# Mixture-of-experts phase: halve the token block size and rework the hidden-activation and transpose buffering around it

A Trainium2 kernel in raw Bass, reviewed for correctness before it was run.

## The reference

~~~python
import numpy as np
import jax
import jax.numpy as jnp
def _softmax(x, axis=-1):
    return jax.nn.softmax(x, axis=axis)
def _gelu(x):
    return jax.nn.gelu(x, approximate=True)
def _silu(x):
    return jax.nn.silu(x)
def _sigmoid(x):
    return jax.nn.sigmoid(x)
def _layernorm(x, axis=-1, eps=1e-05):
    m = jnp.mean(x, axis=axis, keepdims=True)
    v = jnp.var(x, axis=axis, keepdims=True)
    return (x - m) / jnp.sqrt(v + eps)
def _scatter_add(tgt, idx, src, axis=0):
    return tgt.at[idx].add(src)
def _segment_sum(src, seg, n):
    return jax.ops.segment_sum(src, seg, n)
kernel_name = 'mk_xattn_seq_d1_seqx_r4_6f484b'
def setup_inputs(seed: int=0):
    np.random.seed(seed)
    _w = jnp.asarray
    def _rec_inputs():
        import jax
        import jax.numpy as jnp
        _rk = jax.random.key(seed)
        x = -0.0002928 + 1 * jax.random.normal(jax.random.fold_in(_rk, 1), (16, 256, 256), jnp.float32)
        _lenS = 256 - jax.random.randint(jax.random.fold_in(_rk, 7), (16,), 0, max(1, 256 // 4) + 1, jnp.int32)
        _lenS2 = 256 - jax.random.randint(jax.random.fold_in(_rk, 8), (16,), 0, max(1, 256 // 4) + 1, jnp.int32)
        _ctx_1024P = jax.random.normal(jax.random.fold_in(_rk, 11), (16, 16, 256), jnp.float32)
        _ctx_1024c = jax.random.dirichlet(jax.random.fold_in(_rk, 511), 0.3 * jnp.ones((16,), jnp.float32), (16, 256))
        _ctx_1024t = jnp.einsum('bsk,bkd->bsd', _ctx_1024c, _ctx_1024P)
        _ctx_1024t = _ctx_1024t * jax.lax.rsqrt(jnp.mean(jnp.square(_ctx_1024t)) + 1e-12) * 0.953939
        ctx_1024 = -1.39393e-06 + 0.999914 * (_ctx_1024t + 0.3 * jax.random.normal(jax.random.fold_in(_rk, 611), (16, 256, 256), jnp.float32))
        return (x, ctx_1024)
    x, ctx_1024 = _rec_inputs()
    def _L0_xattn_setup():
        import jax, jax.numpy as jnp
        import numpy as np
        B, S, SE, D, H, FF, E, K = (2, 512, 512, 256, 16, 1024, 8, 2)
        HD = D // H
        def _layernorm(x, g, b):
            m = x.mean(-1, keepdims=True)
            v = ((x - m) ** 2).mean(-1, keepdims=True)
            return (x - m) / jnp.sqrt(v + 1e-05) * g + b
        def _attn(q_in, k_in, v_in, wq, bq, wk, bk, wv, bv, wo, bo, causal):
            Bq, Sq, Dm = q_in.shape
            Sk = k_in.shape[1]
            Q = (q_in @ wq + bq).reshape(Bq, Sq, H, HD)
            Kp = (k_in @ wk + bk).reshape(Bq, Sk, H, HD)
            V = (v_in @ wv + bv).reshape(Bq, Sk, H, HD)
            scores = jnp.einsum('bqhd,bkhd->bhqk', Q, Kp) / jnp.sqrt(jnp.float32(HD))
            if causal:
                mask = jnp.tril(jnp.ones((Sq, Sk), bool))
                scores = jnp.where(mask, scores, -jnp.inf)
            a = jax.nn.softmax(scores, axis=-1)
            o = jnp.einsum('bhqk,bkhd->bqhd', a, V).reshape(Bq, Sq, Dm)
            return o @ wo + bo
        def _moe(x, rw, rb, w1, b1, w2, b2):
            T = x.shape[0] * x.shape[1]
            xf = x.reshape(T, D)
            router_weights = jax.nn.softmax(xf @ rw + rb, axis=-1)
            topw, topi = jax.lax.top_k(router_weights, K)
            topw = jax.nn.softmax(topw, axis=-1)
            combine = jnp.zeros((T, E), xf.dtype).at[jnp.arange(T)[:, None], topi].add(topw)
            h = jax.nn.gelu(jnp.einsum('td,edf->etf', xf, w1) + b1[:, None, :], approximate=False)
            eo = jnp.einsum('etf,efd->etd', h, w2) + b2[:, None, :]
            out = jnp.einsum('etd,te->td', eo, combine)
            return out.reshape(x.shape)
        key = jax.random.key(seed)
        ks = jax.random.split(key, 32)
        w = lambda k, shape: jax.random.normal(k, shape, jnp.float32) * 0.02
        inp = {'x': jax.random.normal(ks[0], (B, S, D), jnp.float32), 'encoder_output': jax.random.normal(ks[1], (B, SE, D), jnp.float32), 'sa_wq': w(ks[2], (D, D)), 'sa_bq': jnp.zeros((D,), jnp.float32), 'sa_wk': w(ks[3], (D, D)), 'sa_bk': jnp.zeros((D,), jnp.float32), 'sa_wv': w(ks[4], (D, D)), 'sa_bv': jnp.zeros((D,), jnp.float32), 'sa_wo': w(ks[5], (D, D)), 'sa_bo': jnp.zeros((D,), jnp.float32), 'ca_wq': w(ks[6], (D, D)), 'ca_bq': jnp.zeros((D,), jnp.float32), 'ca_wk': w(ks[7], (D, D)), 'ca_bk': jnp.zeros((D,), jnp.float32), 'ca_wv': w(ks[8], (D, D)), 'ca_bv': jnp.zeros((D,), jnp.float32), 'ca_wo': w(ks[9], (D, D)), 'ca_bo': jnp.zeros((D,), jnp.float32), 'ln1_g': jnp.ones((D,), jnp.float32), 'ln1_b': jnp.zeros((D,), jnp.float32), 'ln2_g': jnp.ones((D,), jnp.float32), 'ln2_b': jnp.zeros((D,), jnp.float32), 'ln3_g': jnp.ones((D,), jnp.float32), 'ln3_b': jnp.zeros((D,), jnp.float32), 'router_w': w(ks[10], (D, E)), 'router_b': jnp.zeros((E,), jnp.float32), 'e_w1': w(ks[11], (E, D, FF)), 'e_b1': jnp.zeros((E, FF), jnp.float32), 'e_w2': w(ks[12], (E, FF, D)), 'e_b2': jnp.zeros((E, D), jnp.float32)}
        return inp
    _L0_xattn_all = _L0_xattn_setup()
    _L0_xattn_in = {k: v for k, v in _L0_xattn_all.items() if k in ('sa_wq', 'sa_bq', 'sa_wk', 'sa_bk', 'sa_wv', 'sa_bv', 'sa_wo', 'sa_bo', 'ca_wq', 'ca_bq', 'ca_wk', 'ca_bk', 'ca_wv', 'ca_bv', 'ca_wo', 'ca_bo', 'ln1_g', 'ln1_b', 'ln2_g', 'ln2_b', 'ln3_g', 'ln3_b', 'router_w', 'router_b', 'e_w1', 'e_b1', 'e_w2', 'e_b2')}
    del _L0_xattn_all
    return {'x': x, 'ctx_1024': ctx_1024, 'L0_xattn_sa_wq': _L0_xattn_in['sa_wq'], 'L0_xattn_sa_bq': _L0_xattn_in['sa_bq'], 'L0_xattn_sa_wk': _L0_xattn_in['sa_wk'], 'L0_xattn_sa_bk': _L0_xattn_in['sa_bk'], 'L0_xattn_sa_wv': _L0_xattn_in['sa_wv'], 'L0_xattn_sa_bv': _L0_xattn_in['sa_bv'], 'L0_xattn_sa_wo': _L0_xattn_in['sa_wo'], 'L0_xattn_sa_bo': _L0_xattn_in['sa_bo'], 'L0_xattn_ca_wq': _L0_xattn_in['ca_wq'], 'L0_xattn_ca_bq': _L0_xattn_in['ca_bq'], 'L0_xattn_ca_wk': _L0_xattn_in['ca_wk'], 'L0_xattn_ca_bk': _L0_xattn_in['ca_bk'], 'L0_xattn_ca_wv': _L0_xattn_in['ca_wv'], 'L0_xattn_ca_bv': _L0_xattn_in['ca_bv'], 'L0_xattn_ca_wo': _L0_xattn_in['ca_wo'], 'L0_xattn_ca_bo': _L0_xattn_in['ca_bo'], 'L0_xattn_ln1_g': _L0_xattn_in['ln1_g'], 'L0_xattn_ln1_b': _L0_xattn_in['ln1_b'], 'L0_xattn_ln2_g': _L0_xattn_in['ln2_g'], 'L0_xattn_ln2_b': _L0_xattn_in['ln2_b'], 'L0_xattn_ln3_g': _L0_xattn_in['ln3_g'], 'L0_xattn_ln3_b': _L0_xattn_in['ln3_b'], 'L0_xattn_router_w': _L0_xattn_in['router_w'], 'L0_xattn_router_b': _L0_xattn_in['router_b'], 'L0_xattn_e_w1': _L0_xattn_in['e_w1'], 'L0_xattn_e_b1': _L0_xattn_in['e_b1'], 'L0_xattn_e_w2': _L0_xattn_in['e_w2'], 'L0_xattn_e_b2': _L0_xattn_in['e_b2']}
def reference(x, ctx_1024, L0_xattn_sa_wq, L0_xattn_sa_bq, L0_xattn_sa_wk, L0_xattn_sa_bk, L0_xattn_sa_wv, L0_xattn_sa_bv, L0_xattn_sa_wo, L0_xattn_sa_bo, L0_xattn_ca_wq, L0_xattn_ca_bq, L0_xattn_ca_wk, L0_xattn_ca_bk, L0_xattn_ca_wv, L0_xattn_ca_bv, L0_xattn_ca_wo, L0_xattn_ca_bo, L0_xattn_ln1_g, L0_xattn_ln1_b, L0_xattn_ln2_g, L0_xattn_ln2_b, L0_xattn_ln3_g, L0_xattn_ln3_b, L0_xattn_router_w, L0_xattn_router_b, L0_xattn_e_w1, L0_xattn_e_b1, L0_xattn_e_w2, L0_xattn_e_b2):
    import jax
    import jax.numpy as jnp
    def _L0_xattn_ref(x, encoder_output, sa_wq, sa_bq, sa_wk, sa_bk, sa_wv, sa_bv, sa_wo, sa_bo, ca_wq, ca_bq, ca_wk, ca_bk, ca_wv, ca_bv, ca_wo, ca_bo, ln1_g, ln1_b, ln2_g, ln2_b, ln3_g, ln3_b, router_w, router_b, e_w1, e_b1, e_w2, e_b2):
        import jax, jax.numpy as jnp
        import numpy as np
        B, S, SE, D, H, FF, E, K = (2, 512, 512, 256, 16, 1024, 8, 2)
        HD = D // H
        def _layernorm(x, g, b):
            m = x.mean(-1, keepdims=True)
            v = ((x - m) ** 2).mean(-1, keepdims=True)
            return (x - m) / jnp.sqrt(v + 1e-05) * g + b
        def _attn(q_in, k_in, v_in, wq, bq, wk, bk, wv, bv, wo, bo, causal):
            Bq, Sq, Dm = q_in.shape
            Sk = k_in.shape[1]
            Q = (q_in @ wq + bq).reshape(Bq, Sq, H, HD)
            Kp = (k_in @ wk + bk).reshape(Bq, Sk, H, HD)
            V = (v_in @ wv + bv).reshape(Bq, Sk, H, HD)
            scores = jnp.einsum('bqhd,bkhd->bhqk', Q, Kp) / jnp.sqrt(jnp.float32(HD))
            if causal:
                mask = jnp.tril(jnp.ones((Sq, Sk), bool))
                scores = jnp.where(mask, scores, -jnp.inf)
            a = jax.nn.softmax(scores, axis=-1)
            o = jnp.einsum('bhqk,bkhd->bqhd', a, V).reshape(Bq, Sq, Dm)
            return o @ wo + bo
        def _moe(x, rw, rb, w1, b1, w2, b2):
            T = x.shape[0] * x.shape[1]
            xf = x.reshape(T, D)
            router_weights = jax.nn.softmax(xf @ rw + rb, axis=-1)
            topw, topi = jax.lax.top_k(router_weights, K)
            topw = jax.nn.softmax(topw, axis=-1)
            combine = jnp.zeros((T, E), xf.dtype).at[jnp.arange(T)[:, None], topi].add(topw)
            h = jax.nn.gelu(jnp.einsum('td,edf->etf', xf, w1) + b1[:, None, :], approximate=False)
            eo = jnp.einsum('etf,efd->etd', h, w2) + b2[:, None, :]
            out = jnp.einsum('etd,te->td', eo, combine)
            return out.reshape(x.shape)
        x = _layernorm(x + _attn(x, x, x, sa_wq, sa_bq, sa_wk, sa_bk, sa_wv, sa_bv, sa_wo, sa_bo, True), ln1_g, ln1_b)
        x = _layernorm(x + _attn(x, encoder_output, encoder_output, ca_wq, ca_bq, ca_wk, ca_bk, ca_wv, ca_bv, ca_wo, ca_bo, False), ln2_g, ln2_b)
        x = _layernorm(x + _moe(x, router_w, router_b, e_w1, e_b1, e_w2, e_b2), ln3_g, ln3_b)
        return x
    x = _L0_xattn_ref(x, ctx_1024, L0_xattn_sa_wq, L0_xattn_sa_bq, L0_xattn_sa_wk, L0_xattn_sa_bk, L0_xattn_sa_wv, L0_xattn_sa_bv, L0_xattn_sa_wo, L0_xattn_sa_bo, L0_xattn_ca_wq, L0_xattn_ca_bq, L0_xattn_ca_wk, L0_xattn_ca_bk, L0_xattn_ca_wv, L0_xattn_ca_bv, L0_xattn_ca_wo, L0_xattn_ca_bo, L0_xattn_ln1_g, L0_xattn_ln1_b, L0_xattn_ln2_g, L0_xattn_ln2_b, L0_xattn_ln3_g, L0_xattn_ln3_b, L0_xattn_router_w, L0_xattn_router_b, L0_xattn_e_w1, L0_xattn_e_b1, L0_xattn_e_w2, L0_xattn_e_b2)
    return x
_drawn_inputs = setup_inputs
def setup_inputs(seed=0):
    import zlib
    import numpy as np
    out = dict(_drawn_inputs(seed))
    spreads = {'L0_xattn_sa_bq': (0.0, 0.8),
     'L0_xattn_sa_bk': (0.0, 0.8),
     'L0_xattn_sa_bv': (0.0, 0.1),
     'L0_xattn_sa_bo': (0.0, 0.1),
     'L0_xattn_ca_bq': (0.0, 0.8),
     'L0_xattn_ca_bk': (0.0, 0.8),
     'L0_xattn_ca_bv': (0.0, 0.1),
     'L0_xattn_ca_bo': (0.0, 0.1),
     'L0_xattn_ln1_g': (1.0, 0.2),
     'L0_xattn_ln1_b': (0.0, 0.1),
     'L0_xattn_ln2_g': (1.0, 0.2),
     'L0_xattn_ln2_b': (0.0, 0.1),
     'L0_xattn_ln3_g': (1.0, 0.2),
     'L0_xattn_ln3_b': (0.0, 0.1),
     'L0_xattn_router_b': (0.0, 0.1),
     'L0_xattn_e_b1': (0.0, 0.341),
     'L0_xattn_e_b2': (0.0, 0.1)}
    factors = {'L0_xattn_sa_wq': 8.0,
     'L0_xattn_sa_wk': 8.0,
     'L0_xattn_sa_wv': 3.009,
     'L0_xattn_ca_wq': 8.0,
     'L0_xattn_ca_wk': 8.0}
    for name, (base, spread) in spreads.items():
        noise = np.random.default_rng([zlib.crc32(name.encode()), seed]).standard_normal(out[name].shape)
        drawn = base * np.exp(spread * noise) if base else spread * noise
        out[name] = jnp.asarray(drawn.astype(out[name].dtype))
    for name, factor in factors.items():
        out[name] = (out[name] * factor).astype(out[name].dtype)
    return out
~~~

## The kernel before

This version passed the check below.

Parts that the change does not touch are left out, as marked.

~~~python
import concourse.bass as bass
from concourse import mybir
from contextlib import ExitStack
F32 = mybir.dt.float32
F32R = mybir.dt.float32r
BF16 = mybir.dt.bfloat16
I32 = mybir.dt.int32
ALU = mybir.AluOpType
ACT = mybir.ActivationFunctionType
AX = mybir.AxisListType
P = 128
B, S, D, H = 16, 256, 256, 16
HD = D // H
ST = S // P
DC = D // P
HC = P // HD
G = 4
GH = H // G
VW = 32
ITEMS = 2 * B
PARTS = 3
MROW = P - 1
SCALE = float(HD) ** -0.5
MASKED = -1.0e30
EPS = 1e-5
E, FF, K = 8, 1024, 2
T = B * S
NT = T // P
BLK = 512
BT = BLK // P
FJ = FF // P
NBLK = (T * K + E * (BLK - 1)) // BLK
LOGB = BLK.bit_length() - 1
NH = NBLK * BT
LAG = 2
WCOLS = DC * FF + FJ * D
def affine(i, times, plus):
    return plus if i is None else i * times + plus
class Item:
    def __init__(self, i, pair, parity, cross):
        self.i, self.pair, self.parity, self.cross = i, pair, parity, cross
    def of_parity(self, per, extra=0):
        return affine(self.i, per, per * self.pair + extra)
    def of_cross(self, per, extra=0):
        return self.of_parity(per, extra - per * B // 2)
    @property
    def batch(self):
        return affine(self.i, 2, 2 * self.pair + self.parity - (B if self.cross else 0))
    def exists(self):
        return self.i is not None or 0 <= 2 * self.pair + self.parity < ITEMS
    def is_number(self, n):
        return self.i is None and 2 * self.pair + self.parity == n
class Cycle:
    def __init__(self, i, pair, parity, cross=None):
        self.i, self.pair, self.parity, self.cross = i, pair, parity, cross
    def is_number(self, n):
# ... lines 57 to 79 left out
def attention_program(nc, x, ctxt, sa, ca, ln1, ln2, router, tables, out):
    stack = ExitStack()
    with stack:
        def sb(name, shape, dt=F32):
            return stack.enter_context(nc.sbuf_tensor(name, shape, dt))
        def sem(name):
            return stack.enter_context(nc.semaphore(name))
        def two(make, name, *a):
            return [make(f"{name}{k}", *a) for k in range(2)]
        x1 = nc.dram_tensor("x1_scratch", (B, P, ST, D), F32, kind="Internal").ap()
        bounce = nc.dram_tensor("qk_bounce", (2, 2, 2, HD, HC * DC * S), F32, kind="Internal").ap()
# ... lines 91 to 142 left out
        def bank(name):
            return stack.enter_context(nc.psum_tensor(name, [P, 512], F32))
        s_bank = [bank("s_bank0"), bank("s_bank1")]
        t_bank = [bank("t_bank0"), bank("t_bank1")]
        av_bank = bank("av_bank")
        misc = [bank("misc0"), bank("misc1"), bank("misc2")]
        ld_w, w_split, w_halved = [sem(f"ld_w{k}") for k in range(4)], sem("w_split"), sem("w_halved")
        ld_qk_bias, ld_rows, const_made = sem("ld_qk_bias"), sem("ld_rows"), sem("const_made")
# ... lines 151 to 164 left out
        dve_max, dve_joined, dve_inv = sem("dve_max"), sem("dve_joined"), sem("dve_inv")
        dve_tr, dve_ot, dve_y = sem("dve_tr"), sem("dve_ot"), sem("dve_y")
        dve_stats, dve_mean = sem("dve_stats"), sem("dve_mean")
        pool_res, pool_eps, pool_rstd = sem("pool_res"), sem("pool_eps"), sem("pool_rstd")
# ... lines 169 to 182 left out
        def _(eng):
# ... lines 184 to 194 left out
            def cycle(c):
# ... lines 196 to 224 left out
                if now.exists():
                    wait(eng, dve_y, c.count(1, -2, 1))
                    eng.dma_start(x_res[j][:, :, :], x1[now.batch] if now.cross else
                                  x[now.batch].rearrange("(t p) d -> p t d", p=P)).then_inc(ld_r[j], 16)
# ... lines 229 to 325 left out
        def _(eng):
            a = nc.scalar
            def halve(k):
                n = names[k]
                eng.wait_ge(ld_w[staging[k]], 16 * landing[k])
                for i in range(DC):
                    if n[1] in "qk":
                        last = a.activation(w_hi[n][:, i:i + 1, :].rearrange("p a (c g d) -> p a c g d", c=DC, d=HD)[:, 0],
                                            by_head(staged[k][:, i:i + 1, :], n)[:, 0], ACT.Copy)
                    else:
                        last = a.activation(w_hi[n][:, i, :], staged[k][:, i, :], ACT.Copy)
                last.then_inc(w_halved, 1)
            halve(0)
            halve(1)
            def cycle(c):
# ... lines 341 to 346 left out
                def from_values(n, g):
                    eng.wait_ge(pe_av, c.count(G, n, g + 1))
                    wait(eng, pe_tr, c.count(2, n - 1, 1 + g // 2))
                    a.activation(heads_t[g][:, :], av_bank[:, 0:S], ACT.Copy).then_inc(act_av, 1)
                def minus_max(half, n):
                    eng.wait_ge(pe_mt, c.count(2, n, 1 + half))
                    it = c.item(n)
                    if not (it.is_number(0) or it.is_number(1)):
                        eng.wait_ge(m_placed[half][it.parity], it.of_parity(16))
                    a.activation(m_neg[half][it.parity][:, :], misc[0][0:H // 2, 0:S], ACT.Copy, scale=-1.0).then_inc(act_m, 1)
                def project(q, bk, ready, done):
                    w = "c" if proj.cross else "s"
# ... lines 359 to 362 left out
                    for i in range(DC):
                        last = a.activation(proj_hi[q][:, i, :], misc[bk][:, i * S:(i + 1) * S], ACT.Identity,
                                            bias=qk_bias[w + q][:, i:i + 1])
                    last.then_inc(done, 1)
                for h in range(H):
                    if now.exists():
# ... lines 369 to 372 left out
                        pr = probs[h // GH % 2][:, h % GH].rearrange("p a s -> p (a s)")
                        a.activation(pr[:, 0:cols], t_bank[h % 2][:, 0:cols], ACT.Exp, scale=SCALE).then_inc(act_exp, 1)
                    if h == 0 and proj.exists():
                        eng.wait_ge(pe_xt, c.count(1, 2, 1))
                        wait(eng, pe_v, c.count(1, 0, 1))
                        a.activation(xt_hi[p][:, :, :], misc[1][:, :].rearrange("p (c t) -> p c t", c=DC), ACT.Copy).then_inc(act_xt, 1)
                    if h in (2, 3) and proj.is_number(0):
                        halve(h)
                    if h == 1 and proj.exists() and proj.cross:
                        eng.wait_ge(pe_ct, c.count(1, 2 - B, 1))
                        a.activation(ct_hi[p][:, :, :], misc[2][:, :].rearrange("p (c t) -> p c t", c=DC), ACT.Copy).then_inc(act_ct, 1)
                    if h == 1 and done.exists():
                        eng.wait_ge(pool_shift, c.count(1, -2, 1))
# ... lines 386 to 401 left out
                    if h == 8 and done.exists() and done.cross:
                        eng.wait_ge(pe_x2t, c.count(1, -2 - B, 1))
                        a.activation(x2t[:, :, :], misc[0][:, :].rearrange("p (c t) -> p c t", c=DC), ACT.Copy).then_inc(act_x2t, 1)
                    if h == 9 and fin.exists():
                        eng.wait_ge(pe_ot, c.count(1, -1, 1))
                        wait(eng, pe_wo, c.count(1, -2, 1))
                        a.activation(ot_hi[:, :, :], misc[1][:, :].rearrange("p (c t) -> p c t", c=DC), ACT.Copy).then_inc(act_ot, 1)
                    if h == 10 and done.exists() and done.cross:
                        eng.wait_ge(pe_lt, c.count(1, -2 - B, 1))
                        a.activation(logits_t[:, :], misc[0][0:E, 0:S], ACT.Identity, bias=rb_sb[:, 0:1]).then_inc(act_lt, 1)
                    if h == 11 and now.exists():
                        from_values(0, 1)
                    if h == 12 and smax.exists():
                        minus_max(0, 1)
                    if h == 12 and done.exists() and done.cross:
                        eng.wait_ge(pe_lg, c.count(1, -2 - B, 1))
                        a.activation(tables.lg[:, bass.ds(done.batch * ST, ST), :],
                                     misc[0][:, S:S + ST * E].rearrange("p (t e) -> p t e", e=E), ACT.Copy).then_inc(act_lg, 1)
                    if h == 15 and now.exists():
                        from_values(0, 2)
            run_cycles(eng, cycle)
        @block.vector
        def _(eng):
# ... lines 425 to 440 left out
            def cycle(c):
# ... lines 442 to 470 left out
                for h in range(H):
# ... lines 472 to 485 left out
                    if h == 1 and proj.exists():
                        eng.wait_ge(act_xt, c.count(1, 2, 1))
                        wait(eng, pe_v, c.count(1, 0, 1))
                        v.tensor_tensor(xt_lo[p][:, :, :], misc[1][:, :].rearrange("p (c t) -> p c t", c=DC),
                                        xt_hi[p][:, :, :].bitcast(F32), ALU.subtract).then_inc(dve_xt, 1)
                    if h == 2 and proj.exists() and proj.cross:
                        eng.wait_ge(act_ct, c.count(1, 2 - B, 1))
                        v.tensor_tensor(ct_lo[p][:, :, :], misc[2][:, :].rearrange("p (c t) -> p c t", c=DC),
                                        ct_hi[p][:, :, :].bitcast(F32), ALU.subtract).then_inc(dve_ct, 1)
                    if h == 5 and proj.exists():
                        low_part("q", 1, act_q, dve_q)
# ... lines 497 to 509 left out
                    if h == 10 and fin.exists():
                        eng.wait_ge(act_ot, c.count(1, -1, 1))
                        wait(eng, pe_wo, c.count(1, -2, 1))
                        v.tensor_tensor(ot_lo[:, :, :], misc[1][:, :].rearrange("p (c t) -> p c t", c=DC),
                                        ot_hi[:, :, :].bitcast(F32), ALU.subtract).then_inc(dve_ot, 1)
                    if h == 11 and smax.exists():
                        if smax.is_number(0):
# ... lines 517 to 525 left out
                    if fin.exists():
                        k = fin.parity
                        if h == 13:
# ... lines 529 to 531 left out
                            v.tensor_tensor(y[k][:, :, :], misc[1][:, :].rearrange("p (t d) -> p t d", t=ST),
                                            x_res[k][:, :, :], ALU.add).then_inc(dve_y, 1)
                        if h == 14:
                            eng.wait_ge(dve_y, c.count(1, -1, 1))
                            for t in range(ST):
                                last = v.bn_stats(stats[:, t, :], y[k][:, t, :])
# ... lines 538 to 548 left out
        def _(eng):
# ... lines 550 to 556 left out
            def cycle(c):
# ... lines 558 to 593 left out
                for h in range(H):
# ... lines 595 to 628 left out
                    if h == 0 and proj.exists():
                        eng.wait_ge(ld_x[p], proj.of_parity(16, 16))
                        wait(eng, dve_y, c.count(1, -2, 1))
                        for i in range(DC):
                            for t in range(ST):
# ... lines 634 to 688 left out
                    if h == 8 and fin.exists():
                        eng.wait_ge(dve_tr, c.count(2, -1, 2))
                        wait(eng, dve_q, c.count(1, 2, 1))
                        wait(eng, dve_y, c.count(1, -2, 1))
                        for i in range(DC):
                            for t in range(ST):
# ... lines 695 to 714 left out
                    if h == 9 and done.exists() and done.cross:
                        eng.wait_ge(act_x2t, c.count(1, -2 - B, 1))
                        for i in range(DC):
                            last = pe.matmul(misc[0][0:E, 0:S], rw_sb[:, i, :], x2t[:, i, :], start=(i == 0), stop=(i == DC - 1))
                        last.then_inc(pe_lt, 1)
                    if h == 11 and done.exists() and done.cross:
                        eng.wait_ge(act_lt, c.count(1, -2 - B, 1))
                        for t in range(ST):
                            last = pe.matmul(misc[0][:, S + t * E:S + (t + 1) * E], logits_t[:, t * P:(t + 1) * P],
                                             ident[0:E, 0:E], start=True, stop=True)
                        last.then_inc(pe_lg, 1)
# ... lines 726 to 747 left out
class Tables:
# ... lines 749 to 761 left out
    def fill(self, g, eng, chain):
        g.memset(self.ones[:, :], 1.0)
        g.memset(self.tri_f[:, :], 0.0).then_inc(chain, 1)
        g.iota(self.blk_at[:, :, :], [[BLK, NBLK], [0, E]], base=0, channel_multiplier=0, allow_small_or_imprecise_dtypes=True)
        g.iota(self.rank_w[:, :], [[-1, E]], base=E, channel_multiplier=0, allow_small_or_imprecise_dtypes=True)
        g.iota(self.lane[:, :], [[1, P]], base=0, channel_multiplier=0, allow_small_or_imprecise_dtypes=True)
# ... lines 768 to 776 left out
def moe_program(nc, x2, tables, b1, w1, w2, b2, g3, b3, out):
    by_token = nc.dram_tensor("by_token", (T * K + NBLK * BLK, D), F32, kind="Internal").ap()
    b1_cols = nc.dram_tensor("b1_cols", (P, E, FJ), F32, kind="Internal").ap()
    outer = ExitStack()
    with outer:
        def keep(name, shape, dt=F32):
            return outer.enter_context(nc.sbuf_tensor(name, shape, dt))
# ... lines 784 to 789 left out
        ld_w1 = [outer.enter_context(nc.semaphore(f"m_ldw1{k}")) for k in range(2)]
        ld_w2 = [outer.enter_context(nc.semaphore(f"m_ldw2{k}")) for k in range(2)]
        x2_back = outer.enter_context(nc.semaphore("x2_back"))
# ... lines 793 to 802 left out
def route(nc, b1, tables, weight, expert_of, from_row, to_row, b1_cols, load_w1, load_w2):
    stack = ExitStack()
    with stack:
        def sb(name, shape, dt=F32):
            return stack.enter_context(nc.sbuf_tensor(name, shape, dt))
        def sem(name):
            return stack.enter_context(nc.semaphore(name))
# ... lines 810 to 847 left out
        def bank(name):
            return stack.enter_context(nc.psum_tensor(name, [P, 512], F32))
        b1_bank, prefix_bank, total_bank, found_bank = bank("b1_bank"), bank("prefix_bank"), bank("total_bank"), bank("found_bank")
        ld = sem("r_ld")
        centred, exped, both_done, counted, known = (sem(f"r_{n}") for n in ("cen", "exp", "both", "cnt", "known"))
# ... lines 853 to 856 left out
        CH = 4
        CW = K * NT // CH
# ... lines 859 to 879 left out
        def _(eng):
            a = nc.scalar
            eng.wait_ge(b1t_done, 1)
            a.activation(b1_turned[:, :], b1_bank[:, 0:E * FJ], ACT.Copy).then_inc(b1t_out, 1)
            eng.wait_ge(centred, 1)
            a.activation(prob[:, :, :], prob[:, :, :], ACT.Exp).then_inc(exped, 1)
# ... lines 886 to 892 left out
        def _(eng):
            pe = nc.tensor
            eng.wait_ge(ld, 16)
            pe.transpose(b1_bank[:, 0:E * FJ], b1_rows[:, :], tables.ident[0:E * FJ, 0:E * FJ]).then_inc(b1t_done, 1)
            eng.wait_ge(both_done, 1)
            every = both[:, :, :].rearrange("p n e -> p (n e)")
            pe.matmul(prefix_bank[:, 0:NT * E], tables.tri[:, :], every, start=True, stop=True)
            pe.matmul(total_bank[:, 0:NT * E], tables.ones[:, :], every, start=True, stop=True).then_inc(counted, 1)
            for c in range(CH):
                eng.wait_ge(numbered, c + 1)
                eng.wait_ge(parted, c + 1)
                for n in range(c * CW, (c + 1) * CW):
                    last = pe.matmul(found_bank[:, 0:2 * NH], at_lane[:, n, :], what[:, n, :, :].rearrange("p a h -> p (a h)"),
                                     start=(n == 0), stop=(n == K * NT - 1))
            last.then_inc(inverted, 1)
        @block.vector
        def _(eng):
# ... lines 910 to 917 left out
            then(v.tensor_reduce(mx[:, :], lg[:, :, :], axis=AX.X, op=ALU.max))
            v.tensor_tensor(prob[:, :, :], lg[:, :, :], mx[:, :].unsqueeze(2).to_broadcast(wide), ALU.subtract).then_inc(centred, 1)
            eng.wait_ge(exped, 1)
            then(v.tensor_reduce(sm[:, :], prob[:, :, :], axis=AX.X, op=ALU.add))
# ... lines 922 to 934 left out
            v.tensor_tensor(both[:, :, :], chosen[:, 0], chosen[:, 1], ALU.add).then_inc(both_done, 1)
            v.tensor_tensor(weight[1][:, :], top[1][:, :], top[0][:, :], ALU.subtract).then_inc(gap_c, 1)
            eng.wait_ge(counted, 1)
            then(v.tensor_copy(totals[:, :, :].rearrange("p n e -> p (n e)"), total_bank[:, 0:NT * E]))
            at, step = totals, 1
            n = 0
            while step < NT:
                to = scan[n % 2]
                v.tensor_copy(to[:, 0:step, :], at[:, 0:step, :])
                then(v.tensor_tensor(to[:, step:NT, :], at[:, step:NT, :], at[:, 0:NT - step, :], ALU.add))
                at, step, n = to, step * 2, n + 1
            then(v.tensor_scalar(cap_i[:, :], at[:, NT - 1, :], float(BLK - 1), None, ALU.add))
            then(v.tensor_scalar(cap_i[:, :], cap_i[:, :], LOGB, LOGB, ALU.logical_shift_right, ALU.logical_shift_left))
            then(v.tensor_copy(cap[:, :], cap_i[:, :]))
            end, step, m = cap, 1, 0
            while step < E:
                to = ends[m % 2]
                v.tensor_copy(to[:, 0:step], end[:, 0:step])
                then(v.tensor_tensor(to[:, step:E], end[:, step:E], end[:, 0:E - step], ALU.add))
                end, step, m = to, step * 2, m + 1
            then(v.tensor_tensor(past[:, :, :], tables.blk_at[:, :, :], end[0:1, :].unsqueeze(1).to_broadcast([1, NBLK, E]), ALU.is_ge))
            then(v.tensor_reduce(count_f[:, :], past[:, :, :], axis=AX.X, op=ALU.add))
            v.tensor_scalar(expert_of[:, :], count_f[:, :], float(E - 1), None, ALU.min).then_inc(known, 1)
            then(v.tensor_tensor(starts[:, :], end[:, :], cap[:, :], ALU.subtract))
            then(v.tensor_tensor(place[:, :, :], at[:, :, :], totals[:, :, :], ALU.subtract))
            then(v.tensor_tensor(place[:, :, :].rearrange("p n e -> p (n e)"), prefix_bank[:, 0:NT * E],
                                 place[:, :, :].rearrange("p n e -> p (n e)"), ALU.add))
# ... lines 962 to 1014 left out
    end = (NBLK - 2) // 2
    for n in range(-2, 2):
        body(Turn(None, n // 2, n % 2))
    with eng.Fori(0, end - 1) as i:
        body(Turn(i, 1, 0))
        body(Turn(i, 1, 1))
    for n in range(2 * end, NBLK + 1):
        body(Turn(None, n // 2, n % 2))
def experts(nc, x2, x2_sb, x2_back, w_raw, ld_w1, ld_w2, load_w1, load_w2, b2, expert_of, ident,
            from_row, to_row, by_token, b1_cols):
    stack = ExitStack()
    with stack:
        def sb(name, shape, dt=F32):
            return stack.enter_context(nc.sbuf_tensor(name, shape, dt))
        def sem(name):
            return stack.enter_context(nc.semaphore(name))
        def two(make, name, *a):
            return [make(f"{name}{k}", *a) for k in range(2)]
        HS = 4
        PIECE = WCOLS // FJ
        wh = two(sb, "wh", [P, WCOLS], F32R)
        wl = two(sb, "wl", [P, WCOLS], F32R)
        x_rows = two(sb, "x_rows", [P, BT, D])
        xh = two(sb, "xh", [P, DC, BLK], F32R)
        xl = two(sb, "xl", [P, DC, BLK], F32R)
        b1_sb = two(sb, "b1_sb", [P, FJ])
        b2_sb = two(sb, "b2_sb", [P, D])
        h = [sb(f"h{k}", [P, BLK]) for k in range(2)]
        hh = [sb(f"hh{k}", [P, BLK], F32R) for k in range(HS)]
        hl = [sb(f"hl{k}", [P, BLK], F32R) for k in range(HS)]
        y_rows = sb("y_rows", [P, BT, D])
        from_now = two(sb, "from_now", [P, BT], I32)
        to_now = sb("to_now", [P, BT], I32)
        carrier = sb("carrier", [P, 1], I32)
        def bank(name):
            return stack.enter_context(nc.psum_tensor(name, [P, 512], F32))
        h_bank = [bank(f"h_bank{k}") for k in range(2)]
        y_bank = [[bank(f"y_bank{k}{n}") for n in range(BT // 2)] for k in range(2)]
        x_bank = [bank(f"x_bank{k}") for k in range(DC)]
        ld_x, ld_b1, ld_b2 = two(sem, "m_ldx"), two(sem, "m_ldb1"), two(sem, "m_ldb2")
        y_stored, from_copied, to_copied = sem("m_stored"), sem("m_from"), sem("m_to")
        pe_x, pe_h, pe_y = sem("m_pe_x"), sem("m_pe_h"), sem("m_pe_y")
        act_w, act_x, act_h = sem("m_act_w"), sem("m_act_x"), sem("m_act_h")
        dve_w, dve_x, dve_hh, dve_hl, dve_y = (sem(f"m_dve_{n}") for n in ("w", "x", "hh", "hl", "y"))
        block = stack.enter_context(nc.Block())
        def piece(t, k):
            return t[:, k * PIECE:(k + 1) * PIECE]
        @block.sync
        def _(eng):
            def expert(b):
                return eng.value_load(expert_of[0:1, bass.ds(b.number, 1)], min_val=0, max_val=E - 1)
            def cycle(c):
                far, near, now = (c.block(n) for n in (2, 1, 0))
                if near.exists():
                    e = expert(near)
                    wait(eng, act_h, c.count(FJ, 0, 0))
                    eng.dma_start(b1_sb[near.parity][:, :], b1_cols[:, e, :]).then_inc(ld_b1[near.parity], 16)
                if now.exists():
                    e = expert(now)
                    wait(eng, dve_y, c.count(1, -1, 0))
                    eng.dma_start(b2_sb[now.parity][:, :], b2[e].partition_broadcast(P)).then_inc(ld_b2[now.parity], 16)
                if now.is_number(0):
                    for q in range(4):
                        eng.dma_start(x2_sb[:, q * NT // 4:(q + 1) * NT // 4, :].rearrange("p (b t) d -> p b t d", t=ST),
                                      x2[q * B // 4:(q + 1) * B // 4].rearrange("b p t d -> p b t d")).then_inc(x2_back, 16)
                if far.exists() and not far.is_number(0):
                    e = expert(far)
                    wait(eng, dve_w, c.count(FJ, 1, FJ // 2))
                    load_w1(eng, e, far.parity)
                    wait(eng, dve_w, c.count(FJ, 1, FJ))
                    load_w2(eng, e, far.parity)
            run_blocks(eng, cycle)
        @block.gpsimd
        def _(eng):
            g = nc.gpsimd
            def cycle(c):
                far, was = c.block(2), c.block(-1)
                if was.exists():
                    wait(eng, y_stored, c.count(16 * BT, -1, 0))
                    g.tensor_copy(to_now[:, :], to_row[:, bass.ds(was.number * BT, BT)]).then_inc(to_copied, 1)
                    eng.wait_ge(dve_y, c.count(1, -1, 1))
                    eng.wait_ge(to_copied, c.count(1, -1, 1))
                    g.tensor_tensor(carrier[:, :], to_row[:, 0:1], to_row[:, 1:2], ALU.add)
                    for t in range(BT):
                        g.indirect_dma_start(by_token, bass.IndirectOffsetOnAxis(ap=to_now[:, t:t + 1], axis=0),
                                             y_rows[:, t, :], None, bounds_check=T * K + NBLK * BLK - 1).then_inc(y_stored, 16)
                if far.exists():
                    wait(eng, ld_x[far.parity], far.of_parity(16 * BT))
                    g.tensor_copy(from_now[far.parity][:, :], from_row[:, bass.ds(far.number * BT, BT)]).then_inc(from_copied, 1)
                    wait(eng, pe_x, c.count(1, 0, 1))
                    eng.wait_ge(from_copied, c.count(1, 2, 1))
                    g.tensor_tensor(carrier[:, :], from_row[:, 0:1], from_row[:, 1:2], ALU.add)
                    for t in range(BT):
                        g.indirect_dma_start(x_rows[far.parity][:, t, :], None, x2.rearrange("b p t d -> (b p t) d"),
                                             bass.IndirectOffsetOnAxis(ap=from_now[far.parity][:, t:t + 1], axis=0),
                                             bounds_check=T - 1).then_inc(ld_x[far.parity], 16)
            run_blocks(eng, cycle)
            eng.wait_ge(y_stored, 16 * BT * NBLK)
        @block.scalar
        def _(eng):
            a = nc.scalar
            def cycle(c):
                near, now = c.block(1), c.block(0)
                j2 = c.parity
                for j in range(FJ):
                    if now.exists():
                        if j == 0:
                            eng.wait_ge(ld_b1[j2], now.of_parity(16, 16))
                        eng.wait_ge(pe_h, c.count(FJ, 0, j + 1))
                        wait(eng, dve_hl, c.count(FJ, 0, j - 1))
                        a.activation(h[j % 2][:, :], h_bank[j % 2][:, :], ACT.Gelu,
                                     bias=b1_sb[j2][:, j:j + 1]).then_inc(act_h, 1)
                    if near.exists():
                        if j == 0:
                            eng.wait_ge(ld_w1[near.parity], near.of_parity(16, 16))
                            wait(eng, pe_h, c.count(FJ, 0, 0))
                        if j == FJ // 2:
                            eng.wait_ge(ld_w2[near.parity], near.of_parity(16, 16))
                            wait(eng, pe_y, c.count(FJ, 0, 0))
                        a.activation(piece(wh[near.parity], j), piece(w_raw, j), ACT.Copy).then_inc(act_w, 1)
                        if j == 3:
                            eng.wait_ge(pe_x, c.count(1, 1, 1))
                            for k in range(DC):
                                last = a.activation(xh[near.parity][:, k, :], x_bank[k][:, :], ACT.Copy)
                            last.then_inc(act_x, 1)
            run_blocks(eng, cycle)
        @block.vector
        def _(eng):
            v = nc.vector
            def cycle(c):
                near, now, was = c.block(1), c.block(0), c.block(-1)
                for j in range(FJ):
                    if j == LAG and was.exists():
                        eng.wait_ge(pe_y, c.count(FJ, -1, FJ))
                        eng.wait_ge(ld_b2[was.parity], was.of_parity(16, 16))
                        wait(eng, y_stored, c.count(16 * BT, -1, 0))
                        for n in range(BT // 2):
                            last = v.tensor_tensor(y_rows[:, 2 * n:2 * n + 2, :],
                                                   y_bank[was.parity][n][:, :].rearrange("p (t d) -> p t d", d=D),
                                                   b2_sb[was.parity][:, :].unsqueeze(1).to_broadcast([P, 2, D]), ALU.add)
                        last.then_inc(dve_y, 1)
                    if now.exists():
                        eng.wait_ge(act_h, c.count(FJ, 0, j + 1))
                        wait(eng, pe_y, c.count(FJ, 0, j + 1 - HS))
                        v.tensor_copy(hh[j % HS][:, :], h[j % 2][:, :]).then_inc(dve_hh, 1)
                        eng.wait_ge(dve_hh, c.count(FJ, 0, j + 1))
                        v.tensor_tensor(hl[j % HS][:, :], h[j % 2][:, :], hh[j % HS][:, :].bitcast(F32),
                                        ALU.subtract).then_inc(dve_hl, 1)
                    if near.exists():
                        wait(eng, pe_h if j < FJ // 2 else pe_y, c.count(FJ, 0, 0))
                        eng.wait_ge(act_w, c.count(FJ, 1, j + 1))
                        v.tensor_tensor(piece(wl[near.parity], j), piece(w_raw, j), piece(wh[near.parity], j).bitcast(F32),
                                        ALU.subtract).then_inc(dve_w, 1)
                        if j == 3:
                            eng.wait_ge(act_x, c.count(1, 1, 1))
                            for k in range(DC):
                                last = v.tensor_tensor(xl[near.parity][:, k, :], x_bank[k][:, :],
                                                       xh[near.parity][:, k, :].bitcast(F32), ALU.subtract)
                            last.then_inc(dve_x, 1)
            run_blocks(eng, cycle)
        @block.tensor
        def _(eng):
            pe = nc.tensor
            def second(c, back, m):
                b = c.block(-back)
                w = [t[b.parity][:, DC * FF + m * D:DC * FF + (m + 1) * D] for t in (wh, wl)]
                eng.wait_ge(dve_hl, c.count(FJ, -back, m + 1))
                if m == 0:
                    wait(eng, dve_y, c.count(1, -2, 1))
                    eng.wait_ge(dve_w, c.count(FJ, 0, FJ))
                for t in range(BT):
                    ts = slice(t * P, (t + 1) * P)
                    for n, (l, r) in enumerate(((hh, w[0]), (hh, w[1]), (hl, w[0]))):
                        last = pe.matmul(y_bank[b.parity][t // 2][:, t % 2 * D:(t % 2 + 1) * D], l[m % HS][:, ts], r,
                                         start=(m == 0 and n == 0 and t % 2 == 0), stop=(m == FJ - 1 and n == 2 and t % 2 == 1))
                last.then_inc(pe_y, 1)
            def cycle(c):
                near, now, was = c.block(1), c.block(0), c.block(-1)
                p = c.parity
                for j in range(FJ):
                    if now.exists():
                        if j == 0:
                            eng.wait_ge(dve_w, c.count(FJ, 0, FJ // 2))
                            eng.wait_ge(dve_x, c.count(1, 0, 1))
                        wait(eng, act_h, c.count(FJ, 0, j - 1))
                        n = 0
                        for a in range(DC):
                            cols = slice(a * FF + j * P, a * FF + (j + 1) * P)
                            for l, r in ((wh, xh), (wh, xl), (wl, xh)):
                                last = pe.matmul(h_bank[j % 2][:, :], l[p][:, cols], r[p][:, a, :],
                                                 start=(n == 0), stop=(n == 3 * DC - 1))
                                n += 1
                        last.then_inc(pe_h, 1)
                    if j < LAG:
                        if was.exists():
                            second(c, 1, FJ - LAG + j)
                    elif now.exists():
                        second(c, 0, j - LAG)
                    if j == 2 and near.exists():
                        eng.wait_ge(ld_x[near.parity], near.of_parity(16 * BT, 16 * BT))
                        wait(eng, dve_x, c.count(1, 0, 1))
                        for a in range(DC):
                            for t in range(BT):
                                last = pe.transpose(x_bank[a][:, t * P:(t + 1) * P],
                                                    x_rows[near.parity][:, t, a * P:(a + 1) * P], ident[:, :])
                        last.then_inc(pe_x, 1)
            run_blocks(eng, cycle)
def combine(nc, x2_sb, x2_back, weight, by_token, g3, b3, out):
    stack = ExitStack()
    with stack:
        def sb(name, shape, dt=F32):
            return stack.enter_context(nc.sbuf_tensor(name, shape, dt))
        def sem(name):
            return stack.enter_context(nc.semaphore(name))
        R = 5
        g_row, b_row = sb("g3_row", [P, D]), sb("b3_row", [P, D])
        got = [sb(f"got{r}", [P, ST, K, D]) for r in range(R)]
        y = [sb(f"y3{k}", [P, ST, D]) for k in range(2)]
        stats = sb("stats3", [P, ST, 6])
        mv = [sb(f"mv3{k}", [P, ST, 2]) for k in range(2)]
        ve, minus_mean = sb("ve3", [P, ST]), sb("minus_mean3", [P, ST])
        rstd = [sb(f"rstd3{k}", [P, ST]) for k in range(2)]
        shift = [sb(f"shift3{k}", [P, ST]) for k in range(2)]
        eps, half, minus_one = sb("eps3", [P, ST]), sb("half3", [P, ST]), sb("minus_one3", [P, ST])
        o = [sb(f"o3{k}", [P, ST, D]) for k in range(2)]
        ld, const = sem("f_ld"), sem("f_const")
        landed = [sem(f"f_landed{r}") for r in range(R)]
        normed, scaled, ve_done, mm_done, rs, shifted = (sem(f"f_{n}") for n in ("norm", "scale", "ve", "mm", "rs", "shift"))
        stored = [sem(f"f_stored{k}") for k in range(2)]
        add0, add1, st_d, mean_d, gained = (sem(f"f_{n}") for n in ("add0", "add1", "st", "mean", "gain"))
        block = stack.enter_context(nc.Block())
# ... lines 1246 to 1291 left out
        def _(eng):
            a = nc.scalar
            for b in range(B):
# ... lines 1295 to 1297 left out
                for t in range(ST):
                    last = a.activation(o[b % 2][:, t, :], y[b % 2][:, t, :], ACT.Identity, scale=rstd[b % 2][:, t:t + 1],
                                        bias=shift[b % 2][:, t:t + 1])
                last.then_inc(normed, 1)
        @block.vector
# ... lines 1303 to 1337 left out
def layer_program(nc, x, ctxt, sa, ca, norms, router, expert_w, out):
    x2 = nc.dram_tensor("x2_scratch", (B, P, ST, D), F32, kind="Internal").ap()
    outer = ExitStack()
    with outer:
        tables = Tables(lambda name, shape, dt=F32: outer.enter_context(nc.sbuf_tensor(name, shape, dt)))
# ... lines 1343 to 1345 left out
_PRE = "L0_xattn_"
_ATT = ["wq", "bq", "wk", "bk", "wv", "bv", "wo", "bo"]
_OUTS = [((B, S, D), "float32")]
def kernel(**inputs):
# ... lines 1350 to 1355 left out
    def given(name):
        a = _np.ascontiguousarray(inputs[name])
        arrays[f"in_{name}_dram"] = a
        return nc.dram_tensor(f"in_{name}_dram", a.shape, _mybir.dt.from_np(a.dtype), kind="ExternalInput").ap()
# ... lines 1360 to 1365 left out
    out = nc.dram_tensor("out_0_dram", _OUTS[0][0], F32, kind="ExternalOutput").ap()
# ... lines 1367 to 1370 left out
~~~

## The change

The expert phase is regrouped from blocks of 512 rows to blocks of 256, so that less work goes into padding rows. The smaller block frees PSUM: both transposed halves of the input now share one bank, each parity of the output accumulator needs one bank, and the hidden activations rotate over four banks instead of two. ScalarE now evaluates Gelu twice from the same bank, once into the rounded F32R tile `hh` and once into the full-precision tile `h`. VectorE is left with only the subtraction that forms `hl`, and the PE can run further ahead.

~~~diff
--- before.py
+++ after.py
@@ -25,9 +25,9 @@
 EPS = 1e-5
 E, FF, K = 8, 1024, 2
 T = B * S
 NT = T // P
-BLK = 512
+BLK = 256
 BT = BLK // P
 FJ = FF // P
 NBLK = (T * K + E * (BLK - 1)) // BLK
 LOGB = BLK.bit_length() - 1
@@ -1038,25 +1038,26 @@
         xh = two(sb, "xh", [P, DC, BLK], F32R)
         xl = two(sb, "xl", [P, DC, BLK], F32R)
         b1_sb = two(sb, "b1_sb", [P, FJ])
         b2_sb = two(sb, "b2_sb", [P, D])
-        h = [sb(f"h{k}", [P, BLK]) for k in range(2)]
+        h = [sb(f"h{k}", [P, BLK]) for k in range(HS)]
         hh = [sb(f"hh{k}", [P, BLK], F32R) for k in range(HS)]
         hl = [sb(f"hl{k}", [P, BLK], F32R) for k in range(HS)]
         y_rows = sb("y_rows", [P, BT, D])
         from_now = two(sb, "from_now", [P, BT], I32)
         to_now = sb("to_now", [P, BT], I32)
         carrier = sb("carrier", [P, 1], I32)
         def bank(name):
             return stack.enter_context(nc.psum_tensor(name, [P, 512], F32))
-        h_bank = [bank(f"h_bank{k}") for k in range(2)]
+        HB = 4
+        h_bank = [bank(f"h_bank{k}") for k in range(HB)]
         y_bank = [[bank(f"y_bank{k}{n}") for n in range(BT // 2)] for k in range(2)]
-        x_bank = [bank(f"x_bank{k}") for k in range(DC)]
+        x_bank = bank("x_bank")
         ld_x, ld_b1, ld_b2 = two(sem, "m_ldx"), two(sem, "m_ldb1"), two(sem, "m_ldb2")
         y_stored, from_copied, to_copied = sem("m_stored"), sem("m_from"), sem("m_to")
         pe_x, pe_h, pe_y = sem("m_pe_x"), sem("m_pe_h"), sem("m_pe_y")
         act_w, act_x, act_h = sem("m_act_w"), sem("m_act_x"), sem("m_act_h")
-        dve_w, dve_x, dve_hh, dve_hl, dve_y = (sem(f"m_dve_{n}") for n in ("w", "x", "hh", "hl", "y"))
+        dve_w, dve_x, dve_hl, dve_y = (sem(f"m_dve_{n}") for n in ("w", "x", "hl", "y"))
         block = stack.enter_context(nc.Block())
         def piece(t, k):
             return t[:, k * PIECE:(k + 1) * PIECE]
         @block.sync
@@ -1120,11 +1121,13 @@
                     if now.exists():
                         if j == 0:
                             eng.wait_ge(ld_b1[j2], now.of_parity(16, 16))
                         eng.wait_ge(pe_h, c.count(FJ, 0, j + 1))
-                        wait(eng, dve_hl, c.count(FJ, 0, j - 1))
-                        a.activation(h[j % 2][:, :], h_bank[j % 2][:, :], ACT.Gelu,
-                                     bias=b1_sb[j2][:, j:j + 1]).then_inc(act_h, 1)
+                        wait(eng, dve_hl, c.count(FJ, 0, j + 1 - HS))
+                        wait(eng, pe_y, c.count(FJ, 0, j + 1 - HS))
+                        for to in (hh, h):
+                            last = a.activation(to[j % HS][:, :], h_bank[j % HB][:, 0:BLK], ACT.Gelu, bias=b1_sb[j2][:, j:j + 1])
+                        last.then_inc(act_h, 1)
                     if near.exists():
                         if j == 0:
                             eng.wait_ge(ld_w1[near.parity], near.of_parity(16, 16))
                             wait(eng, pe_h, c.count(FJ, 0, 0))
@@ -1133,11 +1136,10 @@
                             wait(eng, pe_y, c.count(FJ, 0, 0))
                         a.activation(piece(wh[near.parity], j), piece(w_raw, j), ACT.Copy).then_inc(act_w, 1)
                         if j == 3:
                             eng.wait_ge(pe_x, c.count(1, 1, 1))
-                            for k in range(DC):
-                                last = a.activation(xh[near.parity][:, k, :], x_bank[k][:, :], ACT.Copy)
-                            last.then_inc(act_x, 1)
+                            a.activation(xh[near.parity][:, :, :], x_bank[:, :].rearrange("p (c t) -> p c t", c=DC),
+                                         ACT.Copy).then_inc(act_x, 1)
             run_blocks(eng, cycle)
         @block.vector
         def _(eng):
             v = nc.vector
@@ -1155,23 +1157,19 @@
                         last.then_inc(dve_y, 1)
                     if now.exists():
                         eng.wait_ge(act_h, c.count(FJ, 0, j + 1))
                         wait(eng, pe_y, c.count(FJ, 0, j + 1 - HS))
-                        v.tensor_copy(hh[j % HS][:, :], h[j % 2][:, :]).then_inc(dve_hh, 1)
-                        eng.wait_ge(dve_hh, c.count(FJ, 0, j + 1))
-                        v.tensor_tensor(hl[j % HS][:, :], h[j % 2][:, :], hh[j % HS][:, :].bitcast(F32),
+                        v.tensor_tensor(hl[j % HS][:, :], h[j % HS][:, :], hh[j % HS][:, :].bitcast(F32),
                                         ALU.subtract).then_inc(dve_hl, 1)
                     if near.exists():
                         wait(eng, pe_h if j < FJ // 2 else pe_y, c.count(FJ, 0, 0))
                         eng.wait_ge(act_w, c.count(FJ, 1, j + 1))
                         v.tensor_tensor(piece(wl[near.parity], j), piece(w_raw, j), piece(wh[near.parity], j).bitcast(F32),
                                         ALU.subtract).then_inc(dve_w, 1)
                         if j == 3:
                             eng.wait_ge(act_x, c.count(1, 1, 1))
-                            for k in range(DC):
-                                last = v.tensor_tensor(xl[near.parity][:, k, :], x_bank[k][:, :],
-                                                       xh[near.parity][:, k, :].bitcast(F32), ALU.subtract)
-                            last.then_inc(dve_x, 1)
+                            v.tensor_tensor(xl[near.parity][:, :, :], x_bank[:, :].rearrange("p (c t) -> p c t", c=DC),
+                                            xh[near.parity][:, :, :].bitcast(F32), ALU.subtract).then_inc(dve_x, 1)
             run_blocks(eng, cycle)
         @block.tensor
         def _(eng):
             pe = nc.tensor
@@ -1195,14 +1193,14 @@
                     if now.exists():
                         if j == 0:
                             eng.wait_ge(dve_w, c.count(FJ, 0, FJ // 2))
                             eng.wait_ge(dve_x, c.count(1, 0, 1))
-                        wait(eng, act_h, c.count(FJ, 0, j - 1))
+                        wait(eng, act_h, c.count(FJ, 0, j + 1 - HB))
                         n = 0
                         for a in range(DC):
                             cols = slice(a * FF + j * P, a * FF + (j + 1) * P)
                             for l, r in ((wh, xh), (wh, xl), (wl, xh)):
-                                last = pe.matmul(h_bank[j % 2][:, :], l[p][:, cols], r[p][:, a, :],
+                                last = pe.matmul(h_bank[j % HB][:, 0:BLK], l[p][:, cols], r[p][:, a, :],
                                                  start=(n == 0), stop=(n == 3 * DC - 1))
                                 n += 1
                         last.then_inc(pe_h, 1)
                     if j < LAG:
@@ -1214,9 +1212,9 @@
                         eng.wait_ge(ld_x[near.parity], near.of_parity(16 * BT, 16 * BT))
                         wait(eng, dve_x, c.count(1, 0, 1))
                         for a in range(DC):
                             for t in range(BT):
-                                last = pe.transpose(x_bank[a][:, t * P:(t + 1) * P],
+                                last = pe.transpose(x_bank[:, a * BLK + t * P:a * BLK + (t + 1) * P],
                                                     x_rows[near.parity][:, t, a * P:(a + 1) * P], ident[:, :])
                         last.then_inc(pe_x, 1)
             run_blocks(eng, cycle)
 def combine(nc, x2_sb, x2_back, weight, by_token, g3, b3, out):
~~~

## The check

The check is the build for the chip, then a run in the instruction-level simulator with its race detector on. The run must end, and the outputs must be finite and agree with the reference within bounds. The ways it can end:

A. it passes
B. a data race: two accesses to the same memory (SBUF, PSUM or DRAM) that nothing orders, a PSUM bank conflict among them
C. a semaphore race: a wait that different increments can meet, or an increment or clear that is not ordered with a wait and can change what the wait sees
D. deadlock or hang: instructions wait on each other for ever, whether the build finds the cycle, the simulator stops, or the run times out
E. NaN or inf turns up in an output or on the way
F. wrong values: finite, but they differ from the reference by more than the check allows
G. a read of memory that was never written or still holds another tile's data, or an access out of bounds
H. the build refuses the kernel: no space, an operand or instruction that the hardware rules do not allow, or a check of the builder such as low-precision accumulation
I. the chip stops the program with an error

## The review, before the run

**Sizes.** `BLK = 256` gives `BT = 2`, `LOGB = 8`, and `NBLK = (8192 + 8*255)//256 = 39`. Padded rows total at most 10232 and are a multiple of 256, so at most 9984 = 39*256. The blocks always suffice.

`NH = 78`, so `found_bank[:, 0:2 * NH]` uses 156 columns. `by_token` and its `bounds_check` both derive from `NBLK * BLK`.

**Block loop.** `end = 37//2 = 18`. The head covers -2..1. The loop makes 17 trips and covers 2..35. The tail covers 36..39. The largest `far` in the loop is 37, which exists. `NBLK` was odd (23) and still is, so the shape of the tail is unchanged.

**PSUM space.** Four `h_bank`, two `y_bank` (`BT // 2 = 1`) and one `x_bank` make seven of eight banks.

**`h_bank`, four deep.** The PE writes index 8b+j after `wait(eng, act_h, c.count(FJ, 0, j + 1 - HB))`, which means the Gelu of index 8b+j-4 is done. That is the previous user of the slot, since 8 % 4 = 0. `act_h` rises on the second activation, so both reads are covered. Only columns `0:BLK` are written, and only those are read.

**`hh` and `h`, now both written by ScalarE.** This place deserves the least trust, because the writer of `hh` moved engines.
- VectorE reads both tiles after `act_h` reaches 8b+j+1. The increment sits on the later of two in-order activations.
- The PE reads `hh` after `dve_hl`, which follows `act_h` through VectorE. `wh` already reaches the PE this way through `act_w` and `dve_w`.
- For reuse, ScalarE waits on `dve_hl` and on `pe_y`, each at 8b+j-3. These cover VectorE's reads of `h` and `hh` and the PE's reads of `hh` at index 8b+j-4.
- `hl` is still guarded by VectorE's own `pe_y` wait.
- Removing `dve_hh` leaves no user in the code shown, and the tuple has four names for four semaphores.

**Deadlock.** Gelu j needs `second` of index j-4, which the PE issues at step j-2. Across the block edge, j=2 and j=3 need the previous block's m=6 and m=7, issued at PE steps 0 and 1. At step j the PE needs Gelu j-4 and `hl` j-2. Neither points forward. ScalarE at j=3 needs `pe_x` from PE step 2, which of this block's `hl` needs only index 8b. The sync and Pool chains are unchanged apart from their `BT` factors.

**`x_bank`.** Columns `a * BLK + t * P` fill 512 exactly, and `(c t)` with c=2 matches. ScalarE reads after `pe_x` and VectorE after `act_x`. The PE overwrites after `dve_x` reaches b+1, so the two readers and the next write are ordered. `xh` and `xl` are overwritten only after `pe_h` reaches 8b.

**`y_bank`.** One `start` per bank, at m=0, n=0, t=0. The t=1 columns then find clear bits and overwrite, which is the rule on the Trainium skill's PSUM page. The idiom is the old one. Reuse by parity waits for `dve_y` of block b-2.

**DMA counts.** `ld_x` uses `16 * BT` per block on a parity semaphore. `y_stored` ends at 16*2*39 = 1248, below the old 1472. `b1_sb` is reloaded after `act_h` reaches 8b, which now also covers both Gelu reads of the bias.

**Numerics.** `hh` and `h` are the same Gelu of the same bank and bias, one rounded to F32R, so `hl` is still the remainder. ScalarE already writes F32R tiles such as `proj_hi` and `xh`.

**Space.** Expert buffers shrink or stay equal. `blk_at` grows by 512 bytes per partition and lives through attention, whose full allocation is not shown. The left-out part of `route` might hide a constant tied to 512.

Chances: A 90%, B 2%, C 1%, D 2%, E 0.5%, F 2%, G 0.5%, H 1.5%, I 0.5%.

Forecast: A

## The result

The version passed the check.

## Which parts matter

Each of these was run through the same check:

- the change without its part at lines 1058 to 1126 (from `dve_w, dve_x, dve_hh, dve_hl, dve_y = (sem(f"m_dve_{n}") for n in ("w"`) of the kernel before: was refused by the build ("AssertionError: activation free size mismatch: AP[0] has 256 elements per partition, AP[1] has 512 elements per partition /   line 1114, in experts: @block.scalar /   line 1140, in _: run_blocks(eng, cycle)")
- the change without its part at lines 1170 to 1199 (from `for k in range(DC):`) of the kernel before: was refused by the build ("IndexError: too many indices for AP: access pattern is 1-dimensional, but 2 were indexed /   line 1143, in experts: @block.vector /   line 1174, in _: run_blocks(eng, cycle)")

## Why

**Four hidden banks.** The PE writes `h_bank[j % HB][:, 0:BLK]` after `wait(eng, act_h, c.count(FJ, 0, j + 1 - HB))`. With `HB = 4` and `FJ = 8`, index 8b+j reuses the bank of index 8b+j-4, and the wait says that Gelu has finished. A small slip would have been to loosen this wait and keep two banks. The PE would then know only that Gelu j-3 was done, through `second` at step j-1, while Gelu j-2 could still be reading the bank (not run).

**One increment for two activations.** `for to in (hh, h):` writes `hh` first, and `last.then_inc(act_h, 1)` sits on the write of `h`. ScalarE's queue is in order, so the one increment covers both results and both reads of the bank. An increment on the first activation alone would let VectorE read `h` before it is written. An increment on each would double the count against `c.count(FJ, 0, j + 1)` (neither run).

**Reuse of `h` and `hh`.** The writer of `hh` moved from VectorE to ScalarE. ScalarE waits on `dve_hl` and `pe_y`, both at `j + 1 - HS`, which is the previous user of the slot, four indices back.

The PE's own order gives the same assurance. Gelu j also waits for `pe_h` of step j, and before that the PE ran `second` of index j-3, which waited on `dve_hl`. The Trainium skill's TensorE page says matmuls start and end in program order. So the two explicit waits add no new dependency that could close a cycle: what they wait for stands earlier in the PE's code than the `pe_h` signal that Gelu j needs anyway.

The matching slip is `h` left at two slots under the looser wait. Index j would overwrite a slot read by `hl` j-2, while only `hl` j-3 is known to be done (not run).

**Single `x_bank`.** The four transposes fill columns 0 to 511 through `a * BLK + t * P`. ScalarE reads after `pe_x`, VectorE after `act_x`, and the PE writes again after `wait(eng, dve_x, c.count(1, 0, 1))`. VectorE waiting only on `pe_x` would leave two engines reading one bank unordered (not run).

**Output bank.** With `BT // 2 = 1`, both 128-row tiles share one bank per parity. Only `m == 0 and n == 0 and t % 2 == 0` starts it, and the t=1 columns overwrite because their bits are clear. The idiom is unchanged.

**Block count.** `NBLK` becomes 39, still odd like the old 23. The loop runs 17 trips over blocks 2 to 35, with the rest unrolled. PSUM use is 4 + 2 + 1 = 7 banks.

**Numerics.** `hl` is formed from the stored `h` and the stored `hh`, so it is the remainder whichever engine rounds `hh`.

**What the two reduced runs show.** Without the part at lines 1058 to 1126, the build stopped with "activation free size mismatch: AP[0] has 256 elements per partition, AP[1] has 512 elements per partition". The old Gelu copies the whole 512-column bank into a 256-column `h`. Without the part at lines 1170 to 1199, it stopped with "too many indices for AP": `x_bank[k][:, :]` no longer fits a single tensor. The two runs show that tile shapes and bank indexing must change together.

**What is not settled.** Neither reduced run reached the simulator, so no single wait was tested by removal. The full pass and the counts above carry the ordering. Whether the smaller block is faster is not shown.

## On a chip

The ScalarE skill page says activations are piecewise cubics read from tables and fit to an error budget. The simulator follows PSUM's written bits, so the start idiom of the shared output bank was exercised in the run. Nothing shown is a chip run.

## The review in hindsight

The forecast was right. What decided it was the count under "`hh` and `h`, now both written by ScalarE": the move of the writer to another engine was named as the place to trust least, and each reader was then matched with a wait. The values "each at 8b+j-3" are correct, and so is the deadlock walk, including "j=2 and j=3 need the previous block's m=6 and m=7, issued at PE steps 0 and 1".

One thing could have closed that section faster. Gelu j already waits for `pe_h` of step j, and the PE issued `second` of index j-3 before that. The two ScalarE reuse waits, one with a new lag and one new, therefore ask for nothing the PE's order does not already give, which settles both the reuse and the absence of a new cycle through them. The review reached the same end by checking the waits one at a time, so this is a shorter path and not a correction.

The space check was honest about the attention and `route` allocations that are left out.

## What to carry to other kernels

When a buffer's depth changes, recompute the waits that guard its reuse against every engine that touches it: the lag in such a wait must not exceed the new depth, unless some other order is shown to cover the difference. When the writer of a tile moves to another engine, list its readers again and find the wait that now orders each, and check that one increment sits on the last of several writes. A change of block size ties tile shapes, bank widths and indexing together; here the build refused both reduced versions, but a build refusal says nothing about ordering.
